# A change to a kernel

A Trainium2 kernel in Tile for eight cores. Each change is traced through the code before it is run; then its result is given, and at the end why.

## The inputs

From the reference program:

~~~python
kernel_name = 'mk_xattn_ffn_d1_seqx_r4_397407'
~~~

The reference program's inputs, by name, type and shape, before any split over the cores:

~~~text
x: bfloat16 [4, 512, 256]
ctx_1024: bfloat16 [4, 512, 256]
mask_BxS2_ff1: bfloat16 [4, 512]
L0_xattn_wq: bfloat16 [256, 256]
L0_xattn_wk: bfloat16 [256, 256]
L0_xattn_wv: bfloat16 [256, 256]
L0_xattn_ln_gamma: bfloat16 [256]
L0_xattn_ln_beta: bfloat16 [256]
L0_xattn_dense_w: bfloat16 [256, 256]
L0_xattn_dense_b: bfloat16 [256]
L0_ffn_gate_w: bfloat16 [8, 256]
L0_ffn_w1: bfloat16 [8, 1024, 256]
L0_ffn_w2: bfloat16 [8, 256, 1024]
~~~

## The kernel

This version passes the check below.

~~~python
import numpy as np
import ml_dtypes
from concourse import mybir, bass
from concourse.libnrt import PhysicalAddress
from concourse.replica_groups import get_dma_mask_from_physical, logical_to_physical_core_id
AF = mybir.ActivationFunctionType
OP = mybir.AluOpType
BF = mybir.dt.bfloat16
F32 = mybir.dt.float32
ALL = [list(range(8))]
AX = mybir.AxisListType
CAP = 96
NU = CAP // 16
TH = CAP
TH0 = 64
TH1 = 80
PIECES = ((0, 1), (1, 3), (4, 2))
GROUPS = ((0, 0, 128, 4), (1, 0, 64, 5), (1, 64, 128, NU))
def input_shard_spec():
    b = ("core_a", "core_b")
    return {
        "ctx_1024": (b, "hbm", None),
        "mask_BxS2_ff1": (b, "hbm"),
    }
def _consts():
    p = np.arange(128)
    blk = (p[:, None] // 16 == p[None, :] // 16).astype(np.float32)
    tri = (p[:, None] < p[None, :]).astype(np.float32)
    iota8 = np.broadcast_to(np.arange(8)[None, :], (128, 8))
    blkq = ((p[:, None] % 32) // 16 == np.arange(32)[None, :] // 16).astype(np.float32)
    iota_ce = np.broadcast_to(np.repeat(np.arange(1, CAP + 1), 8)[None, :], (128, 8 * CAP))
    iota_ce = np.where(iota_ce > TH, -1, iota_ce)
    a, g, m = p // 32, (p // 4) % 8, p % 4
    perm = np.zeros((128, 128))
    perm[p, g * 16 + a * 4 + m] = 1
    sid = 16 * np.arange(NU)[None, :] + p[:, None] // 8 + 1
    return np.concatenate([blkq, iota8, blk, tri, perm, sid, iota_ce], axis=1).astype(ml_dtypes.bfloat16)
NC1 = 32 + 8 + 3 * 128 + NU
def kernel(tc, ins, outs):
    nc = tc.nc
    V, S, G, T, SP = nc.vector, nc.scalar, nc.gpsimd, nc.tensor, nc.sync
    x, ctx, msk = ins["x"], ins["ctx_1024"], ins["mask_BxS2_ff1"]
    wq, wk, wv = ins["L0_xattn_wq"], ins["L0_xattn_wk"], ins["L0_xattn_wv"]
    gam, bet = ins["L0_xattn_ln_gamma"], ins["L0_xattn_ln_beta"]
    dw, db = ins["L0_xattn_dense_w"], ins["L0_xattn_dense_b"]
    gw, w1, w2 = ins["L0_ffn_gate_w"], ins["L0_ffn_w1"], ins["L0_ffn_w2"]
    out = outs[0]
    cd = nc.inline_tensor(_consts(), name="ktable")
    S.preload_act_table_set("natural_log_exp_and_others")
    def rsqrt(out_ap, in_ap, eps, scale=1.0):
        S.activation(out=out_ap, in_=in_ap, func=AF.Ln, scale=scale, bias=eps)
        S.activation(out=out_ap, in_=out_ap, func=AF.Exp, scale=-0.5)
    with (
        tc.sbuf_pool(name="sb", bufs=1) as sb,
        tc.tile_pool(name="wk2", bufs=2) as wp,
        tc.psum_pool(name="ps", bufs=1) as ps,
        tc.manual_schedule(),
    ):
        def tp():
            return ps.tile([128, 1024], BF, name="tp", tag="tp", bufs=2)
        def mm():
            return ps.tile([128, 512], F32, name="mm", tag="mm", bufs=4)
        def sm():
            return ps.tile([128, 512], F32, name="sm", tag="sm", bufs=1)
        cst = sb.tile([128, NC1 + 8 * CAP], BF, name="cst")
        ones = sb.tile([128, 128], BF, name="ones")
        ident_t = sb.tile([128, 128], BF, name="ident")
        fulls = sb.tile([128, 3], BF, name="fulls")
        thr = sb.tile([128, 1], F32, name="thr")
        sid = sb.tile([128, NU], F32, name="sid")
        pa = sb.tile([128, 128], BF, name="pa")
        pb = sb.tile([128, 128], BF, name="pb")
        warm = sb.tile([128, 512], BF, name="warm")
        ctx_s = sb.tile([128, 2, 256], BF, name="ctx_s")
        x_s = sb.tile([128, 2, 256], BF, name="x_s")
        x_r = sb.tile([128, 2, 256], BF, name="x_r")
        wk_s = sb.tile([128, 2, 256], BF, name="wk_s")
        wv_s = sb.tile([128, 2, 256], BF, name="wv_s")
        wq_s = sb.tile([128, 2, 256], BF, name="wq_s")
        dw_s = sb.tile([128, 2, 256], BF, name="dw_s")
        w1_s = sb.tile([128, 8, 256], BF, name="w1_s")
        w2_s = sb.tile([128, 2, 1024], BF, name="w2_s")
        gw_s = sb.tile([8, 256], BF, name="gw_s")
        msk_s = sb.tile([128, 2], BF, name="msk_s")
        gb = sb.tile([128, 2, 256], BF, name="gb")
        db_s = sb.tile([1, 256], BF, name="db_s")
        KVx = sb.tile([128, 4, 2, 128], BF, name="KVx")
        ident = ident_t[:]
        def keep_warm(n):
            p = ps.tile([128, 512], F32, name="wt", tag="wt", bufs=1)
            for _ in range(n):
                T.matmul(p[:], lhsT=warm[:, 0:128], rhs=warm[:], start=True, stop=True)
        pid = SP.partition_id()
        S.dma_start(out=ctx_s[:], in_=ctx[0, :, :].rearrange("(p j) d -> p j d", j=2))
        S.dma_start(out=wk_s[:], in_=wk[:, :].rearrange("(k p) n -> p k n", p=128))
        S.dma_start(out=wv_s[:], in_=wv[:, :].rearrange("(k p) n -> p k n", p=128))
        xv = x[:, :, :].flatten_outer_dims().rearrange("(s k c i) d -> s c k i d", s=2, k=8, c=8)
        for s_ in range(2):
            SP.dma_start(out=x_s[:, s_, :], in_=xv[s_, pid, :, :, :])
        SP.dma_start(out=wq_s[:], in_=wq[:, :].rearrange("(k p) n -> p k n", p=128))
        SP.dma_start(out=dw_s[:], in_=dw[:, :].rearrange("(k p) n -> p k n", p=128))
        SP.dma_start(out=gw_s[:], in_=gw[:, :])
        SP.dma_start(out=db_s[:], in_=db[:].unsqueeze(0))
        SP.dma_start(out=x_r[:], in_=x[:, :, :].flatten_outer_dims().rearrange("(t p c) d -> c p t d", t=2, c=8)[pid, :, :, :])
        SP.dma_start(out=w1_s[:], in_=w1[pid, :, :].rearrange("(t p) d -> p t d", p=128))
        SP.dma_start(out=w2_s[:], in_=w2[pid, :, :].rearrange("(t p) f -> p t f", p=128))
        V.memset(ones[:], 1.0)
        V.memset(warm[:], 0.0)
        V.memset(fulls[:, 0:1], TH / TH0)
        V.memset(fulls[:, 1:2], TH / TH1)
        V.memset(fulls[0:64, 2:3], TH / TH1)
        V.memset(fulls[64:128, 2:3], 0.0)
        V.memset(thr[0:64], TH1 + 0.5)
        V.memset(thr[64:128], TH + 0.5)
        V.memset(pb[:], -1.0 / 256)
        G.affine_select(out=ident, in_=ones[:], pattern=[[-1, 128]], compare_op=OP.is_equal, fill=0.0, base=0, channel_multiplier=1)
        G.memset(KVx[:], 0.0)
        G.dma_start(out=msk_s[:], in_=msk[0, :].rearrange("(p j) -> p j", j=2))
        G.dma_start(out=gb[:, 0, :], in_=gam[:].partition_broadcast(128))
        G.dma_start(out=gb[:, 1, :], in_=bet[:].partition_broadcast(128))
        G.dma_start(out=cst[:, 0:NC1], in_=cd[:, 0:NC1])
        G.dma_start(out=cst[:, NC1:NC1 + 8 * CAP], in_=cd[:, NC1:NC1 + 8 * CAP])
        V.tensor_tensor(out=pa[:], in0=ident, in1=pb[:], op=OP.add)
        blkq = cst[:, 0:32]
        iota8 = cst[:, 32:40]
        blk = cst[:, 40:168]
        tri = cst[:, 168:296]
        perm = cst[:, 296:424]
        iota_ce = cst[:, NC1:NC1 + 8 * CAP]
        keep_warm(5)
        ctxT = sb.tile([128, 2, 256], BF, name="ctxT")
        for k in range(2):
            p = tp()
            for j in range(2):
                T.transpose(p[:, j * 128:(j + 1) * 128], ctx_s[:, j, k * 128:(k + 1) * 128], ident)
            (V.tensor_copy if k else S.copy)(out=ctxT[:, k, :], in_=p[:, 0:256])
        keep_warm(1)
        em = sb.tile([128, 2], F32, name="em")
        em2 = sb.tile([128, 2], F32, name="em2")
        kp = sb.tile([128, 2, 256], BF, name="kp")
        vv = sb.tile([128, 2, 2, 130], BF, name="vv")
        gq = sb.tile([128, 2, 2, 32], BF, name="gq")
        e2x = sb.tile([128, 2], F32, name="e2x")
        mx_x = sb.tile([128, 2], F32, name="mx_x")
        epx = sb.tile([128, 2], F32, name="epx")
        G.tensor_copy(out=em[:], in_=msk_s[:])
        G.tensor_tensor(out=em2[:], in0=em[:], in1=em[:], op=OP.mult)
        for j in range(2):
            G.tensor_copy(out=vv[:, j, :, 128:129], in_=em[:, j:j + 1].unsqueeze(1).broadcast_to([128, 2, 1]))
            G.tensor_copy(out=vv[:, j, :, 129:130], in_=em2[:, j:j + 1].unsqueeze(1).broadcast_to([128, 2, 1]))
        for q in range(4):
            r = slice(q * 32, (q + 1) * 32)
            G.tensor_tensor(
                out=gq[r, :, :, :].rearrange("p g i n -> p (g i) n"),
                in0=gb[r, :, :].rearrange("p g (i n) -> p (g i) n", i=2)[:, :, q * 32:(q + 1) * 32],
                in1=blkq[r, :].unsqueeze(1).broadcast_to([32, 4, 32]), op=OP.mult)
        G.tensor_copy(out=sid[:], in_=cst[:, 424:424 + NU])
        xb = sb.tile([128, 2, 256], BF, name="xb")
        st = sb.tile([128, 2, 2, 6], F32, name="stk")
        mv = sb.tile([128, 2, 2, 2], F32, name="mvk")
        rr = sb.tile([128, 2, 2], F32, name="rrk")
        nm = sb.tile([128, 2, 2], F32, name="nmk")
        kts = [sb.tile([128, 256], BF, name=f"kt{j}") for j in range(2)]
        def project(w, j):
            p = mm()
            for k in range(2):
                T.matmul(p[:, 0:256], lhsT=ctxT[:, k, j * 128:(j + 1) * 128], rhs=(wk_s, wv_s)[w][:, k, :], start=(k == 0), stop=(k == 1))
            V.bn_stats(out=st[:, w, j, :], in_=p[:, 0:256])
            V.bn_aggr(out=mv[:, w, j, :], in_=st[:, w, j, :])
            return p
        w1T = sb.tile([128, 2, 1024], BF, name="w1T")
        w2T = sb.tile([128, 8, 256], BF, name="w2T")
        def w_transposes(n):
            p = ps.tile([128, 1024], BF, name="wt", tag="mm", bufs=4)
            for t in range(8):
                src = w1_s[:, t, n * 128:(n + 1) * 128] if n < 2 else w2_s[:, t % 2, ((n - 2) * 4 + t // 2) * 128:((n - 2) * 4 + t // 2 + 1) * 128]
                T.transpose(p[:, t * 128:(t + 1) * 128], src, ident)
            return p
        def w_evac(p, n, h, E):
            dst = (w1T[:, n, :] if n < 2 else w2T[:, (n - 2) * 4:(n - 1) * 4, :].rearrange("p t d -> p (t d)"))[:, h * 512:(h + 1) * 512]
            (S.copy if E is S else E.tensor_copy)(out=dst, in_=p[:, h * 512:(h + 1) * 512])
        gpf = sb.tile([128, 2, 2], F32, name="gpf")
        stq = sb.tile([128, 2, 6], F32, name="stq")
        mvq = sb.tile([128, 2, 2], F32, name="mvq")
        rsq = sb.tile([128, 2], F32, name="rsq")
        nmq = sb.tile([128, 2], F32, name="nmq")
        qn = [sb.tile([128, 256], BF, name=f"qn{t}") for t in range(2)]
        rd = sb.tile([128, 2], F32, name="rd")
        dwc = [sb.tile([128, 512], BF, name=f"dwc{k}") for k in range(2)]
        dbc = sb.tile([1, 512], BF, name="dbc")
        gc = sb.tile([8, 256], BF, name="gc")
        rg = sb.tile([8, 1], F32, name="rg")
        rb = sb.tile([1, 1], F32, name="rb")
        gT = sb.tile([128, 2, 8], BF, name="gT")
        junk8 = sb.tile([8, 256], BF, name="junk8")
        xT = sb.tile([128, 2, 256], BF, name="xT")
        wq_c = sb.tile([128, 2, 256], BF, name="wq_c")
        pk = [project(0, j) for j in range(2)]
        px = tp()
        for k in range(2):
            for s_ in range(2):
                T.transpose(px[:, (k * 2 + s_) * 128:(k * 2 + s_ + 1) * 128], x_s[:, s_, k * 128:(k + 1) * 128], ident)
        for s_ in range(2):
            junk = wp.tile([128, 256], BF, name="junk")
            S.activation(out=junk[:], in_=x_s[:, s_, :], func=AF.Square, scale=1e-3 / 16, accum_out=e2x[:, s_:s_ + 1])
        pv = [project(1, j) for j in range(2)]
        rsqrt(rr[:, 0, :], mv[:, 0, :, 1], 1e-6)
        S.copy(out=xT[:].rearrange("p k t -> p (k t)"), in_=px[:, 0:512])
        wqp = ps.tile([128, 512], F32, name="wqp", tag="tp", bufs=2)
        for i in range(2):
            for k in range(2):
                T.matmul(wqp[:, i * 256:(i + 1) * 256], lhsT=(pa if i == k else pb)[:], rhs=wq_s[:, k, :], start=(k == 0), stop=(k == 1))
        V.scalar_tensor_tensor(out=nm[:, 0, :], in0=mv[:, 0, :, 0], scalar=-1.0, in1=rr[:, 0, :], op0=OP.mult, op1=OP.mult)
        S.activation(out=kts[0][:], in_=pk[0][:, 0:256], func=AF.Identity, scale=rr[:, 0, 0:1], bias=nm[:, 0, 0:1])
        V.tensor_scalar(out=kts[1][:], in0=pk[1][:, 0:256], scalar1=rr[:, 0, 1:2], scalar2=nm[:, 0, 1:2], op0=OP.mult, op1=OP.add)
        gps = ps.tile([128, 512], F32, name="gps", tag="wt", bufs=1)
        for s_ in range(2):
            for k in range(2):
                T.matmul(gps[:, 4 + s_:5 + s_], lhsT=xT[:, k, s_ * 128:(s_ + 1) * 128], rhs=pb[:, 0:1], start=(k == 0), stop=(k == 1))
        for g in range(2):
            for i in range(2):
                T.matmul(gps[:, g * 2 + i:g * 2 + i + 1], lhsT=gb[0:1, g, i * 128:(i + 1) * 128], rhs=ones[0:1, 0:1], start=True, stop=True)
        S.activation(out=rr[:, 1, :], in_=mv[:, 1, :, 1], func=AF.Ln, bias=1e-6)
        S.activation(out=mx_x[:], in_=gps[:, 4:6], func=AF.Copy, scale=1e-3)
        S.copy(out=gpf[:, 0, :], in_=gps[:, 0:2])
        S.activation(out=gpf[:, 1, :], in_=gps[:, 2:4], func=AF.Copy, bias=1e-6)
        S.activation(out=rr[:, 1, :], in_=rr[:, 1, :], func=AF.Exp, scale=-0.5)
        G.tensor_tensor(out=mx_x[:], in0=mx_x[:], in1=mx_x[:], op=OP.mult)
        G.tensor_tensor(out=epx[:], in0=e2x[:], in1=mx_x[:], op=OP.subtract)
        G.tensor_scalar(out=epx[:], in0=epx[:], scalar1=0.0, scalar2=1e-11, op0=OP.max, op1=OP.add)
        S.copy(out=wq_c[:].rearrange("p k t -> p (k t)"), in_=wqp[:])
        qps = [sm(), ps.tile([128, 512], F32, name="qps1", tag="tp", bufs=2)]
        for s_ in range(2):
            for k in range(2):
                T.matmul(qps[s_][:, 0:256], lhsT=xT[:, k, s_ * 128:(s_ + 1) * 128], rhs=wq_c[:, k, :], start=(k == 0), stop=(k == 1))
        V.tensor_tensor(out=kts[1][:], in0=kts[1][:], in1=gb[:, 0, :], op=OP.mult)
        V.tensor_tensor(out=kts[0][:], in0=kts[0][:], in1=gb[:, 0, :], op=OP.mult)
        V.tensor_tensor(out=rr[:, 1, :], in0=rr[:, 1, :], in1=em2[:], op=OP.mult)
        V.tensor_tensor(out=kts[0][:], in0=kts[0][:], in1=gb[:, 1, :], op=OP.add)
        V.scalar_tensor_tensor(out=nm[:, 1, :], in0=mv[:, 1, :, 0], scalar=-1.0, in1=rr[:, 1, :], op0=OP.mult, op1=OP.mult)
        V.tensor_tensor(out=kts[1][:], in0=kts[1][:], in1=gb[:, 1, :], op=OP.add)
        for j in range(2):
            V.tensor_scalar(out=kp[:, j, :], in0=kts[j][:], scalar1=0.0, scalar2=1e-6, op0=OP.max, op1=OP.add)
        for j in range(2):
            S.activation(out=vv[:, j, :, 0:128], in_=pv[j][:, 0:256].rearrange("p (i n) -> p i n", i=2), func=AF.Identity, scale=rr[:, 1, j:j + 1], bias=nm[:, 1, j:j + 1])
        for s_ in range(2):
            V.bn_stats(out=stq[:, s_, :], in_=qps[s_][:, 0:256])
        for s_ in range(2):
            V.bn_aggr(out=mvq[:, s_, :], in_=stq[:, s_, :])
        kvp = mm()
        for j in range(2):
            for i in range(2):
                T.matmul(kvp[:, i * 130:(i + 1) * 130], lhsT=kp[:, j, i * 128:(i + 1) * 128], rhs=vv[:, j, i, :], start=(j == 0 and i == 0), stop=(j == 1), skip_group_check=True)
        kvv = kvp[:, 0:260].rearrange("p (i n) -> p i n", i=2)
        kvt = sb.tile([128, 2, 32], F32, name="kvt")
        kvb = sb.tile([128, 2, 34], BF, name="kvb")
        for s_ in range(2):
            S.activation(out=rsq[:, s_:s_ + 1], in_=mvq[:, s_, 1:2], func=AF.Ln, bias=epx[:, s_:s_ + 1])
        S.activation(out=rsq[:], in_=rsq[:], func=AF.Exp, scale=-0.5)
        for q in range(4):
            r = slice(q * 32, (q + 1) * 32)
            V.tensor_tensor(out=kvt[r, :, :], in0=kvv[r, :, q * 32:(q + 1) * 32], in1=gq[r, 0, :, :], op=OP.mult)
        V.scalar_tensor_tensor(out=nmq[:], in0=mvq[:, :, 0], scalar=-1.0, in1=rsq[:], op0=OP.mult, op1=OP.mult)
        V.tensor_copy(out=kvb[:, :, 32:34], in_=kvv[:, :, 128:130])
        for i in range(2):
            V.scalar_tensor_tensor(out=kvb[:, i, 0:32], in0=gq[:, 1, i, :], scalar=kvv[:, i, 129:130], in1=kvt[:, i, :], op0=OP.mult, op1=OP.add)
        V.tensor_scalar(out=qn[1][:], in0=qps[1][:, 0:256], scalar1=rsq[:, 1:2], scalar2=nmq[:, 1:2], op0=OP.mult, op1=OP.add)
        ekv = sb.tile([128, 8, 68], BF, name="ekv")
        with tc.collective(replica_groups=ALL, shared_outs=[ekv[:]], sems=1) as cc:
            cc.remote_dma_broadcast_einops(ekv[:], kvb[:].rearrange("p i n -> p (i n)"), remote_sem=cc.sems[0], repeat="R p f -> S p R f")
            cc.wait_inc(cc.sems[0], 16, acquire=[ekv[:]])
        S.activation(out=qn[0][:], in_=qps[0][:, 0:256], func=AF.Identity, scale=rsq[:, 0:1], bias=nmq[:, 0:1])
        for k in range(2):
            junk = wp.tile([128, 256], BF, name="junk")
            S.activation(out=junk[:], in_=dw_s[:, k, :], func=AF.Copy, scale=1.0 / 256, accum_out=rd[:, k:k + 1])
        S.activation(out=junk8[0:1, :], in_=db_s[:], func=AF.Copy, scale=1.0 / 256, accum_out=rb[:])
        G.tensor_scalar(out=dwc[0][:, 0:256], in0=dw_s[:, 0, :], scalar1=rd[:, 0:1], scalar2=None, op0=OP.subtract)
        wt0 = w_transposes(0)
        w_evac(wt0, 0, 0, V)
        pq = [tp(), tp()]
        for s_ in range(2):
            for i in range(2):
                T.transpose(pq[i][:, s_ * 128:(s_ + 1) * 128], qn[s_][:, i * 128:(i + 1) * 128], ident)
        zq = [sb.tile([128, 16, 4, 4], BF, name=f"zq{i}") for i in range(2)]
        q1 = sb.tile([128, 16, 4, 2, 4], BF, name="q1")
        for i in range(2):
            zo, zi = zq[i][:].rearrange("p a b m -> p b m a"), pq[i][:, 0:256].rearrange("p (b m a) -> p b m a", b=4, m=4)
            if i:
                V.tensor_scalar(out=zo, in0=zi, scalar1=gpf[:, 0, i:i + 1], scalar2=gpf[:, 1, i:i + 1], op0=OP.mult, op1=OP.add)
            else:
                S.activation(out=zo, in_=zi, func=AF.Identity, scale=gpf[:, 0, i:i + 1], bias=gpf[:, 1, i:i + 1])
        wt1 = w_transposes(1)
        ek = ekv[:].rearrange("p (b s) (i n) -> p b s i n", b=4, i=2)
        kss = sb.tile([128, 4, 2], F32, name="kss")
        V.tensor_tensor(out=kss[:], in0=ek[:, :, 0, :, 32], in1=ek[:, :, 1, :, 32], op=OP.add)
        for i in (1, 0):
            V.tensor_scalar(out=q1[:].rearrange("p a b h m -> p h (a b) m")[:, i, :, :], in0=zq[i][:].rearrange("p a b m -> p (a b) m"), scalar1=1e-6, scalar2=None, op0=OP.max)
        every = [sb.tile([r1 - r0, 8, 256], BF, name=f"every{g}") for g, (_, r0, r1, _) in enumerate(GROUPS)]
        qs = sb.tile([128, 16, 32], BF, name="qs")
        denp = [sm(), ps.tile([128, 512], F32, name="den1", tag="tp", bufs=2)]
        nump = mm()
        den = sb.tile([128, 512], F32, name="den")
        att = sb.tile([128, 512], BF, name="att")
        attr = sb.tile([128, 2, 16, 16], BF, name="attr")
        attT = sb.tile([128, 2, 2, 128], BF, name="attT")
        w_evac(wt0, 0, 1, S)
        def spread(h):
            V.tensor_tensor(
                out=qs[:, h * 8:(h + 1) * 8, :].rearrange("p a (g m) -> p a g m", m=4),
                in0=q1[:, h * 8:(h + 1) * 8].rearrange("p a b h m -> p a (b h) m"),
                in1=kss[:].rearrange("p b h -> p (b h)").unsqueeze(1).unsqueeze(3).broadcast_to([128, 8, 8, 4]), op=OP.mult)
        def den_sum(h):
            T.matmul(denp[h][:, 0:256], lhsT=blk, rhs=qs[:, h * 8:(h + 1) * 8, :].rearrange("p a g -> p (a g)"), start=True, stop=True)
        spread(0)
        for q in range(4):
            r = slice(q * 32, (q + 1) * 32)
            (G if q >= 2 else V).tensor_tensor(out=KVx[r, :, :, q * 32:(q + 1) * 32], in0=ek[r, :, 0, :, 0:32], in1=ek[r, :, 1, :, 0:32], op=OP.add)
        spread(1)
        for k in range(2):
            if k:
                G.tensor_scalar(out=dwc[k][:, 0:256], in0=dw_s[:, k, :], scalar1=rd[:, k:k + 1], scalar2=None, op0=OP.subtract)
            G.tensor_tensor(out=dwc[k][:, 256:512], in0=dwc[k][:, 0:256], in1=gb[:, 0, :], op=OP.mult)
        G.tensor_tensor(out=xb[:], in0=x_r[:], in1=gb[:, 1, :].unsqueeze(1).broadcast_to([128, 2, 256]), op=OP.add)
        G.memset(every[0][:], 0.0)
        den_sum(0)
        V.tensor_scalar(out=dbc[:, 0:256], in0=db_s[:], scalar1=rb[:], scalar2=None, op0=OP.subtract)
        w_evac(wt1, 1, 0, V)
        V.tensor_tensor(out=dbc[:, 256:512], in0=dbc[:, 0:256], in1=gb[0:1, 0, :], op=OP.mult)
        nv = nump[:].rearrange("p (a b h m) -> p a b h m", a=16, b=4, h=2)
        for b in range(4):
            for i in range(2):
                T.matmul(nv[:, :, b, i, :], lhsT=KVx[:, b, i, :], rhs=q1[:, :, b, i, :], start=True, stop=True)
        den_sum(1)
        wt2 = w_transposes(2)
        for h in range(2):
            S.activation(out=den[:, h * 256:(h + 1) * 256], in_=denp[h][:, 0:256], func=AF.Ln, bias=1e-6)
            S.activation(out=den[:, h * 256:(h + 1) * 256], in_=den[:, h * 256:(h + 1) * 256], func=AF.Exp, scale=-1.0)
        w_evac(wt1, 1, 1, S)
        wt3 = w_transposes(3)
        ops = [sm(), mm()]
        pt = [tp(), tp()]
        for h in range(2):
            V.tensor_tensor(out=att[:, h * 256:(h + 1) * 256], in0=nump[:, h * 256:(h + 1) * 256], in1=den[:, h * 256:(h + 1) * 256], op=OP.mult)
            V.transpose(out=attr[:, :, h * 8:(h + 1) * 8, :].rearrange("p h a e -> p a h e"), in_=att[:, h * 256:(h + 1) * 256])
        def attT_half(h):
            for j in range(2):
                T.transpose(pt[h][:, j * 128:(j + 1) * 128], attr[:, j, h * 8:(h + 1) * 8, :].rearrange("p a e -> p (a e)"), perm)
            (V.tensor_copy if h else S.copy)(
                out=attT[:, h, :, :].rearrange("p t (x l m) -> p l (t x) m", l=2, m=4),
                in_=pt[h][:, 0:256].rearrange("p (l x m) -> p l x m", l=2, m=4))
        T.matmul(ops[0][:], lhsT=ones[0:1, :], rhs=dbc[:], start=True, stop=False)
        attT_half(0)
        T.matmul(ops[1][:], lhsT=ones[0:1, :], rhs=dbc[:], start=True, stop=False)
        w_evac(wt2, 2, 0, S)
        w_evac(wt2, 2, 1, S)
        S.activation(out=junk8[:], in_=gw_s[:], func=AF.Copy, scale=1.0 / 256, accum_out=rg[:])
        attT_half(1)
        T.matmul(ops[0][:], lhsT=attT[:, 0, 0, :], rhs=dwc[0][:], start=False, stop=False)
        T.matmul(ops[1][:], lhsT=attT[:, 0, 1, :], rhs=dwc[0][:], start=False, stop=False)
        w_evac(wt3, 3, 0, V)
        x2 = sb.tile([128, 2, 256], BF, name="x2")
        x2T = sb.tile([128, 2, 256], BF, name="x2T")
        lp = sm()
        so = sb.tile([128, 2], F32, name="so")
        p2 = [tp(), tp()]
        for t in range(2):
            T.matmul(ops[t][:], lhsT=attT[:, 1, t, :], rhs=dwc[1][:], start=False, stop=True)
        so2 = sb.tile([128, 6], F32, name="so2")
        so3 = sb.tile([128, 2, 2], F32, name="so3")
        junk = wp.tile([128, 256], BF, name="junk")
        S.activation(out=junk[:], in_=ops[0][:, 0:256], func=AF.Square, scale=1.0 / 16, accum_out=so3[:, 0, 1:2])
        V.bn_stats(out=so2[:], in_=ops[1][:, 0:256])
        V.bn_aggr(out=so3[:, 1, :], in_=so2[:])
        V.tensor_scalar(out=gc[:], in0=gw_s[:], scalar1=rg[:], scalar2=None, op0=OP.subtract)
        for t in range(2):
            rsqrt(so[:, t:t + 1], so3[:, t, 1:2], 1e-6)
            V.scalar_tensor_tensor(out=x2[:, t, :], in0=ops[t][:, 256:512], scalar=so[:, t:t + 1], in1=xb[:, t, :], op0=OP.mult, op1=OP.add)
        w_evac(wt3, 3, 1, S)
        keep_warm(5)
        gTp = ps.tile([128, 1024], BF, name="gTp", tag="wt", bufs=1)
        for k in range(2):
            T.transpose(gTp[:, k * 8:(k + 1) * 8], gc[:, k * 128:(k + 1) * 128], ident[0:8, 0:8])
        S.copy(out=gT[:].rearrange("p k e -> p (k e)"), in_=gTp[:, 0:16])
        for t in range(2):
            for k in range(2):
                T.transpose(p2[t][:, k * 128:(k + 1) * 128], x2[:, t, k * 128:(k + 1) * 128], ident)
            S.copy(out=x2T[:, :, t * 128:(t + 1) * 128], in_=p2[t][:, 0:256].rearrange("p (k n) -> p k n", k=2))
        for t in range(2):
            for k in range(2):
                T.matmul(lp[:, t * 8:(t + 1) * 8], lhsT=x2T[:, k, t * 128:(t + 1) * 128], rhs=gT[:, k, :], start=(k == 0), stop=(k == 1))
        xn3 = sb.tile([128, 2, 256], BF, name="xn3")
        rs3 = sb.tile([128, 2], F32, name="rs3")
        st3 = sb.tile([128, 2, 6], F32, name="st3")
        mv3 = sb.tile([128, 2, 2], F32, name="mv3")
        for t in range(2):
            V.bn_stats(out=st3[:, t, :], in_=x2[:, t, :])
        for t in range(2):
            V.bn_aggr(out=mv3[:, t, :], in_=st3[:, t, :])
        rsqrt(rs3[:], mv3[:, :, 1], 1e-5)
        mx = sb.tile([128, 2, 8], F32, name="mx")
        lg = lp[:, 0:16].rearrange("p (t e) -> p t e", t=2)
        ix = sb.tile([128, 2, 8], mybir.dt.uint32, name="ix")
        oh = sb.tile([128, 2, 2, 8], BF, name="oh")
        mask = sb.tile([128, 2, 8], BF, name="mask")
        pm = sb.tile([128, 2, 8], BF, name="pm")
        for t in range(2):
            V.max(out=mx[:, t, :], in_=lg[:, t, :])
        for t in range(2):
            V.max_index(out=ix[:, t, :], in_max=mx[:, t, :], in_values=lg[:, t, :])
        dl = sb.tile([128, 2], F32, name="dl")
        ee = sb.tile([128, 2], F32, name="ee")
        g1 = sb.tile([128, 2, 2], F32, name="g1")
        og = sb.tile([128, 2, 2, 8], BF, name="og")
        pmr = sb.tile([128, 2, 16, 8], BF, name="pmr")
        gtr = sb.tile([128, 2, 16, 8], BF, name="gtr")
        G.tensor_tensor(out=dl[:], in0=mx[:, :, 1], in1=mx[:, :, 0], op=OP.subtract)
        for t in range(2):
            S.activation(out=ee[:, t:t + 1], in_=dl[:, t:t + 1], func=AF.Exp, scale=rs3[:, t:t + 1])
        V.tensor_tensor(
            out=oh[:], in0=iota8.unsqueeze(1).unsqueeze(1).broadcast_to([128, 2, 2, 8]),
            in1=ix[:, :, 0:2].unsqueeze(3).broadcast_to([128, 2, 2, 8]), op=OP.is_equal)
        V.tensor_tensor(out=mask[:], in0=oh[:, :, 0, :], in1=oh[:, :, 1, :], op=OP.add)
        G.tensor_scalar(out=g1[:, :, 0], in0=ee[:], scalar1=1.0, scalar2=None, op0=OP.add)
        for t in range(2):
            V.tensor_scalar(out=xn3[:, t, :], in0=x2[:, t, :], scalar1=mv3[:, t, 0:1], scalar2=rs3[:, t:t + 1], op0=OP.subtract, op1=OP.mult)
        keep_warm(4)
        pp = sm()
        for n, (lhsT, t) in enumerate(((tri, 0), (ones[:], 0), (tri, 1))):
            o = 8 * (n > 0)
            for r in range(2):
                T.matmul(pp[:, o:o + 8], lhsT=lhsT, rhs=oh[:, t, r, :], start=(n < 2 and r == 0), stop=(n != 1 and r == 1))
        V.scalar_tensor_tensor(out=pm[:].rearrange("p t e -> p (t e)"), in0=pp[:, 0:16], scalar=1.0, in1=mask[:].rearrange("p t e -> p (t e)"), op0=OP.add, op1=OP.mult)
        S.copy(out=pmr[:], in_=pm[:].unsqueeze(2).broadcast_to([128, 2, 16, 8]))
        cpp = ps.tile([128, 512], F32, name="cpp", tag="tp", bufs=2)
        for o, c, t, first, last in ((0, ones[:, 0:1], 0, True, False), (0, ones[:, 0:1], 1, False, True), (8, fulls[:, 0:1], 0, True, True),
                                     (16, fulls[:, 1:2], 0, True, False), (16, fulls[:, 2:3], 1, False, True)):
            T.matmul(cpp[0:1, o:o + 8], lhsT=c, rhs=mask[:, t, :], start=first, stop=last)
        keep_warm(3)
        sel = sb.tile([128, 2, 8 * CAP], BF, name="sel")
        def select(n):
            c0, c1 = PIECES[n][0] * 128, (PIECES[n][0] + PIECES[n][1]) * 128
            for t in range(2):
                if t or n < 2:
                    V.tensor_tensor(
                        out=sel[:, t, c0:c1].rearrange("p (c e) -> p c e", e=8), in0=iota_ce[:, c0:c1].rearrange("p (c e) -> p c e", e=8),
                        in1=pm[:, t, :].unsqueeze(1).broadcast_to([128, (c1 - c0) // 8, 8]), op=OP.is_equal)
        cmx = sb.tile([1, 8], F32, name="cmx")
        cmi = sb.tile([1, 1], mybir.dt.int32, name="cmi")
        xs = [sb.tile([128, 8, 2, 16 * w], BF, name=f"xs{n}") for n, (_, w) in enumerate(PIECES)]
        xr = [sb.tile([128, 8, 2, 16 * w], BF, name=f"xr{n}") for n, (_, w) in enumerate(PIECES)]
        with tc.collective(replica_groups=ALL, shared_outs=[r[:] for r in xr], sems=3) as cc:
            select(0)
            select(1)
            V.reciprocal(out=g1[:, :, 0], in_=g1[:, :, 0])
            G.tensor_tensor(out=g1[:, :, 1], in0=ee[:], in1=g1[:, :, 0], op=OP.mult)
            G.tensor_tensor(
                out=og[:].rearrange("p t s e -> p (t s) e"), in0=oh[:].rearrange("p t s e -> p (t s) e"),
                in1=g1[:].rearrange("p t s -> p (t s)").unsqueeze(2).broadcast_to([128, 4, 8]), op=OP.mult)
            G.tensor_tensor(
                out=gtr[:], in0=og[:, :, 0, :].unsqueeze(2).broadcast_to([128, 2, 16, 8]),
                in1=og[:, :, 1, :].unsqueeze(2).broadcast_to([128, 2, 16, 8]), op=OP.add)
            for n, (u, w) in enumerate(PIECES):
                if n == 1:
                    select(2)
                if n == 2:
                    V.max(out=cmx[:], in_=cpp[0:1, 0:24])
                    V.tensor_copy(out=cmi[:], in_=cmx[:, 0:1])
                for k in range(2):
                    p = mm()
                    for t in (0, 1) if n < 2 else (1,):
                        T.matmul(p[:, 0:128 * w], lhsT=xn3[:, t, k * 128:(k + 1) * 128], rhs=sel[:, t, u * 128:(u + w) * 128], start=(t == 0 or n == 2), stop=(t == 1))
                    (V.tensor_copy if k else S.copy)(out=xs[n][:, :, k, :], in_=p[:, 0:128 * w].rearrange("p (c e) -> p e c", e=8))
                cc.remote_dma_broadcast_einops(
                    xr[n][:].rearrange("p r k c -> p r (k c)"), xs[n][:].rearrange("p r k c -> p r (k c)"),
                    remote_sem=cc.sems[n], rearrange="R p S f -> S p R f")
                cc.wait_inc(cc.sems[n], 16, acquire=[xr[n][:]])
        most = nc.values_load(cmi[:], min_val=0, max_val=256)
        tb = ps.tile([128, 512], F32, name="tb", tag="wt", bufs=1)
        for o, src in ((0, pmr), (256, gtr)):
            for t in range(2):
                T.matmul(tb[:, o + t * 128:o + (t + 1) * 128], lhsT=src[:, t, :, :].rearrange("p c e -> p (c e)"), rhs=ident, start=True, stop=True)
        tbs = sb.tile([128, 512], BF, name="tbs")
        S.copy(out=tbs[:], in_=tb[:])
        cT = sb.tile([128, 2, NU, 128], BF, name="cT")
        def weigh(t, u):
            V.scalar_tensor_tensor(
                out=cT[:, t, u, :], in0=tbs[:, t * 128:(t + 1) * 128], scalar=sid[:, u:u + 1],
                in1=tbs[:, 256 + t * 128:256 + (t + 1) * 128], op0=OP.is_equal, op1=OP.mult)
        for g in (1, 2):
            G.memset(every[g][:], 0.0)
        ys = sb.tile([128, NU, 256], BF, name="ys")
        yr = sb.tile([128, NU, 256], BF, name="yr")
        fin = [sb.tile([r1 - r0, 256], BF, name=f"fin{g}") for g, (_, r0, r1, _) in enumerate(GROUPS)]
        def overflow():
            go = sb.tile([128, 2, 8], F32, name="go")
            xoT = sb.tile([128, 2, 256], BF, name="xoT")
            V.tensor_scalar(out=go[:, 0, :], in0=pm[:, 0, :], scalar1=TH0 + 0.5, scalar2=None, op0=OP.is_gt)
            V.tensor_scalar(out=go[:, 1, :], in0=pm[:, 1, :], scalar1=thr[:], scalar2=None, op0=OP.is_gt)
            V.tensor_tensor(out=go[:], in0=go[:], in1=gtr[:, :, 0, :], op=OP.mult)
            acc = sb.tile([128, 2, 256], F32, name="acc")
            V.tensor_copy(out=acc[:], in_=x2[:])
            for t in range(2):
                p = tp()
                for k in range(2):
                    T.transpose(p[:, k * 128:(k + 1) * 128], xn3[:, t, k * 128:(k + 1) * 128], ident)
                V.tensor_copy(out=xoT[:, :, t * 128:(t + 1) * 128], in_=p[:, 0:256].rearrange("p (k n) -> p k n", k=2))
            with tc.For_i(0, 8) as e:
                u1 = wp.tile([128, 8, 256], BF, name="u1")
                u2 = wp.tile([128, 2, 1024], BF, name="u2")
                u1T = wp.tile([128, 2, 1024], BF, name="u1T")
                u2T = wp.tile([128, 8, 256], BF, name="u2T")
                ho = wp.tile([128, 8, 256], BF, name="ho")
                SP.dma_start(out=u1[:], in_=w1[e, :, :].rearrange("(t p) d -> p t d", p=128))
                S.dma_start(out=u2[:], in_=w2[e, :, :].rearrange("(t p) f -> p t f", p=128))
                for n in range(4):
                    p = tp()
                    for t in range(8):
                        src = u1[:, t, n * 128:(n + 1) * 128] if n < 2 else u2[:, t % 2, ((n - 2) * 4 + t // 2) * 128:((n - 2) * 4 + t // 2 + 1) * 128]
                        T.transpose(p[:, t * 128:(t + 1) * 128], src, ident)
                    (V.tensor_copy if n % 2 else S.copy)(out=u1T[:, n, :] if n < 2 else u2T[:, (n - 2) * 4:(n - 1) * 4, :].rearrange("p t d -> p (t d)"), in_=p[:])
                for t in range(8):
                    p = mm()
                    for k in range(2):
                        T.matmul(p[:, 0:256], lhsT=u1T[:, k, t * 128:(t + 1) * 128], rhs=xoT[:, k, :], start=(k == 0), stop=(k == 1))
                    S.activation(out=ho[:, t, :], in_=p[:, 0:256], func=AF.Relu)
                for s_ in range(2):
                    p = mm()
                    for t in range(8):
                        T.matmul(p[:, 0:256], lhsT=ho[:, t, s_ * 128:(s_ + 1) * 128], rhs=u2T[:, t, :], start=(t == 0), stop=(t == 7))
                    V.scalar_tensor_tensor(out=acc[:, s_, :], in0=p[:, 0:256], scalar=go[:, s_, bass.ds(e, 1)], in1=acc[:, s_, :], op0=OP.mult, op1=OP.add)
            V.tensor_copy(out=x2[:], in_=acc[:])
        with tc.collective(replica_groups=ALL, shared_outs=[yr[:]] + [e[:] for e in every], sems=8) as cc:
            def ret(n, u0, u1):
                cc.remote_dma_broadcast_einops(
                    yr[:, u0:u1, :].rearrange("p u d -> p (u d)"), ys[:, u0:u1, :].rearrange("p u d -> p (u d)"),
                    remote_sem=cc.sems[n], rearrange="R (S c) f -> S (c R) f", sizes={"c": 16})
                cc.wait_inc(cc.sems[n], 16, acquire=[yr[:, u0:u1, :]])
            hT = [sb.tile([128, 8, w, 128], BF, name=f"hT{n}") for n, (_, w) in enumerate(PIECES)]
            def layer1(n):
                w = PIECES[n][1]
                for t in range(8):
                    p = mm()
                    for k in range(2):
                        T.matmul(
                            p[:, 0:128 * w].rearrange("p (u r c) -> p u r c", r=8, c=16), lhsT=w1T[:, k, t * 128:(t + 1) * 128],
                            rhs=xr[n][:, :, k, :].rearrange("p r (u c) -> p u r c", c=16), start=(k == 0), stop=(k == 1))
                    dst = hT[n][:, t, :, :].rearrange("p u c -> p (u c)")
                    if t % 2 == 0:
                        S.activation(out=dst, in_=p[:, 0:128 * w], func=AF.Relu)
                    else:
                        V.tensor_scalar(out=dst, in0=p[:, 0:128 * w], scalar1=0.0, scalar2=None, op0=OP.max)
            def layer2(u, E):
                p = mm()
                n = max(n for n, (u0, _) in enumerate(PIECES) if u0 <= u)
                for t in range(8):
                    T.matmul(p[:, 0:256], lhsT=hT[n][:, t, u - PIECES[n][0], :], rhs=w2T[:, t, :], start=(t == 0), stop=(t == 7))
                (S.copy if E is S else E.tensor_copy)(out=ys[:, u, :], in_=p[:, 0:256])
            layer1(0)
            layer1(1)
            with tc.If(most > TH):
                overflow()
            for u in range(4):
                weigh(0, u)
            fp = [sm(), ps.tile([128, 512], F32, name="fp1", tag="tp", bufs=2), ps.tile([128, 512], F32, name="fp2", tag="tp", bufs=2)]
            ov = out[:, :, :].flatten_outer_dims().rearrange("(t p c) d -> t p c d", t=2, c=8)
            def combine(g, u0, u1):
                t, r0, r1, nu = GROUPS[g]
                if u0 == 0 and t:
                    T.matmul(fp[g][0:r1 - r0, 0:256], lhsT=ident[:, r0:r1], rhs=x2[:, t, :], start=True, stop=False)
                for u in range(u0, u1):
                    T.matmul(fp[g][0:r1 - r0, 0:256], lhsT=cT[:, t, u, r0:r1], rhs=yr[:, u, :], start=(u == 0 and t == 0), stop=(u == nu - 1))
            def deliver(n, g):
                for arm in tc.SwitchCoreId([mybir.EngineType.Pool]):
                    me = arm.logical % 8
                    chip = [logical_to_physical_core_id(arm.logical - me + k, arm.node_id_4) for k in range(8)]
                    masks = [get_dma_mask_from_physical(k, chip[0]) for k in chip]
                    to = PhysicalAddress.from_phys(chip[0], node_id=arm.node_id_4)
                    cc.remote_dma(
                        every[g][:, me, :], fin[g][:], remote_sem=cc.sems[n], local_sem=cc.sems[7],
                        pid=to.pnc, routing_id=to.rid, dma_engine_mask=masks[me])
                    if me == 0:
                        cc.wait_inc(cc.sems[n], sum(bin(k).count("1") for k in masks), acquire=[every[g][:]])
                    if g == 2:
                        cc.wait_inc(cc.sems[7], 3 * bin(masks[me]).count("1"), acquire_for_writing=[f[:] for f in fin], block_collective=True)
            layer2(0, V)
            for u in range(3):
                weigh(1, u)
            layer2(1, S)
            ret(0, 0, 2)
            layer2(2, V)
            for u in range(3, 6):
                weigh(1, u)
            layer2(3, S)
            ret(1, 2, 4)
            layer1(2)
            combine(0, 0, 4)
            V.tensor_tensor(out=fin[0][:], in0=fp[0][:, 0:256], in1=x2[:, 0, :], op=OP.add)
            deliver(4, 0)
            layer2(4, V)
            ret(2, 4, 5)
            SP.dma_start(out=ov[0, 0:64], in_=every[0][0:64, :, :])
            SP.dma_start(out=ov[0, 64:128], in_=every[0][64:128, :, :])
            layer2(5, S)
            ret(3, 5, 6)
            combine(1, 0, 5)
            V.tensor_copy(out=fin[1][:], in_=fp[1][0:64, 0:256])
            combine(2, 0, 5)
            deliver(5, 1)
            SP.dma_start(out=ov[1, 0:64], in_=every[1][:])
            combine(2, 5, 6)
            S.copy(out=fin[2][:], in_=fp[2][0:64, 0:256])
            deliver(6, 2)
            SP.dma_start(out=ov[1, 64:128], in_=every[2][:])
~~~

## The check

Each version is built for the chip and then run in the instruction-level simulator with its race detector on. The run must end, and the outputs must be finite and agree with the reference within bounds. A version can fail by a data race, a semaphore race, a deadlock, NaN or inf, wrong values, a read of memory that it has not written, or a refusal by the build. The simulator fills memory that was never written with NaN and refuses most reads of bytes that still belong to an earlier tile. Tile gives a tile its slot at its first write; tiles of one tag take their slots in the order in which the code first writes them, while other ready work may be reordered; a deadlock over slots is found when the kernel is built.

## Change 1, to the kernel above

~~~diff
--- before.py
+++ after.py
@@ -170,9 +170,10 @@
             return p
         w1T = sb.tile([128, 2, 1024], BF, name="w1T")
         w2T = sb.tile([128, 8, 256], BF, name="w2T")
-        def w_transposes(n):
-            p = ps.tile([128, 1024], BF, name="wt", tag="mm", bufs=4)
-            for t in range(8):
+        def w_transposes(n, p=None, t0=0, t1=8):
+            if p is None:
+                p = ps.tile([128, 1024], BF, name="wt", tag="mm", bufs=4)
+            for t in range(t0, t1):
                 src = w1_s[:, t, n * 128:(n + 1) * 128] if n < 2 else w2_s[:, t % 2, ((n - 2) * 4 + t // 2) * 128:((n - 2) * 4 + t // 2 + 1) * 128]
                 T.transpose(p[:, t * 128:(t + 1) * 128], src, ident)
             return p
@@ -273,7 +274,6 @@
         for k in range(2):
             junk = wp.tile([128, 256], BF, name="junk")
             S.activation(out=junk[:], in_=dw_s[:, k, :], func=AF.Copy, scale=1.0 / 256, accum_out=rd[:, k:k + 1])
-        S.activation(out=junk8[0:1, :], in_=db_s[:], func=AF.Copy, scale=1.0 / 256, accum_out=rb[:])
         G.tensor_scalar(out=dwc[0][:, 0:256], in0=dw_s[:, 0, :], scalar1=rd[:, 0:1], scalar2=None, op0=OP.subtract)
         wt0 = w_transposes(0)
         w_evac(wt0, 0, 0, V)
@@ -290,6 +290,7 @@
             else:
                 S.activation(out=zo, in_=zi, func=AF.Identity, scale=gpf[:, 0, i:i + 1], bias=gpf[:, 1, i:i + 1])
         wt1 = w_transposes(1)
+        wt2 = w_transposes(2, None, 0, 4)
         ek = ekv[:].rearrange("p (b s) (i n) -> p b s i n", b=4, i=2)
         kss = sb.tile([128, 4, 2], F32, name="kss")
         V.tensor_tensor(out=kss[:], in0=ek[:, :, 0, :, 32], in1=ek[:, :, 1, :, 32], op=OP.add)
@@ -304,6 +305,7 @@
         attr = sb.tile([128, 2, 16, 16], BF, name="attr")
         attT = sb.tile([128, 2, 2, 128], BF, name="attT")
         w_evac(wt0, 0, 1, S)
+        S.activation(out=junk8[0:1, :], in_=db_s[:], func=AF.Copy, scale=1.0 / 256, accum_out=rb[:])
         def spread(h):
             V.tensor_tensor(
                 out=qs[:, h * 8:(h + 1) * 8, :].rearrange("p a (g m) -> p a g m", m=4),
@@ -323,6 +325,7 @@
         G.tensor_tensor(out=xb[:], in0=x_r[:], in1=gb[:, 1, :].unsqueeze(1).broadcast_to([128, 2, 256]), op=OP.add)
         G.memset(every[0][:], 0.0)
         den_sum(0)
+        w_transposes(2, wt2, 4, 8)
         V.tensor_scalar(out=dbc[:, 0:256], in0=db_s[:], scalar1=rb[:], scalar2=None, op0=OP.subtract)
         w_evac(wt1, 1, 0, V)
         V.tensor_tensor(out=dbc[:, 256:512], in0=dbc[:, 0:256], in1=gb[0:1, 0, :], op=OP.mult)
@@ -331,7 +334,6 @@
             for i in range(2):
                 T.matmul(nv[:, :, b, i, :], lhsT=KVx[:, b, i, :], rhs=q1[:, :, b, i, :], start=True, stop=True)
         den_sum(1)
-        wt2 = w_transposes(2)
         for h in range(2):
             S.activation(out=den[:, h * 256:(h + 1) * 256], in_=denp[h][:, 0:256], func=AF.Ln, bias=1e-6)
             S.activation(out=den[:, h * 256:(h + 1) * 256], in_=den[:, h * 256:(h + 1) * 256], func=AF.Exp, scale=-1.0)
@@ -474,11 +476,11 @@
                     xr[n][:].rearrange("p r k c -> p r (k c)"), xs[n][:].rearrange("p r k c -> p r (k c)"),
                     remote_sem=cc.sems[n], rearrange="R p S f -> S p R f")
                 cc.wait_inc(cc.sems[n], 16, acquire=[xr[n][:]])
-        most = nc.values_load(cmi[:], min_val=0, max_val=256)
         tb = ps.tile([128, 512], F32, name="tb", tag="wt", bufs=1)
         for o, src in ((0, pmr), (256, gtr)):
             for t in range(2):
                 T.matmul(tb[:, o + t * 128:o + (t + 1) * 128], lhsT=src[:, t, :, :].rearrange("p c e -> p (c e)"), rhs=ident, start=True, stop=True)
+        most = nc.values_load(cmi[:], min_val=0, max_val=256)
         tbs = sb.tile([128, 512], BF, name="tbs")
         S.copy(out=tbs[:], in_=tb[:])
         cT = sb.tile([128, 2, NU, 128], BF, name="cT")
@@ -486,8 +488,6 @@
             V.scalar_tensor_tensor(
                 out=cT[:, t, u, :], in0=tbs[:, t * 128:(t + 1) * 128], scalar=sid[:, u:u + 1],
                 in1=tbs[:, 256 + t * 128:256 + (t + 1) * 128], op0=OP.is_equal, op1=OP.mult)
-        for g in (1, 2):
-            G.memset(every[g][:], 0.0)
         ys = sb.tile([128, NU, 256], BF, name="ys")
         yr = sb.tile([128, NU, 256], BF, name="yr")
         fin = [sb.tile([r1 - r0, 256], BF, name=f"fin{g}") for g, (_, r0, r1, _) in enumerate(GROUPS)]
@@ -556,9 +556,11 @@
                     T.matmul(p[:, 0:256], lhsT=hT[n][:, t, u - PIECES[n][0], :], rhs=w2T[:, t, :], start=(t == 0), stop=(t == 7))
                 (S.copy if E is S else E.tensor_copy)(out=ys[:, u, :], in_=p[:, 0:256])
             layer1(0)
-            layer1(1)
             with tc.If(most > TH):
                 overflow()
+            for g in (1, 2):
+                G.memset(every[g][:], 0.0)
+            layer1(1)
             for u in range(4):
                 weigh(0, u)
             fp = [sm(), ps.tile([128, 512], F32, name="fp1", tag="tp", bufs=2), ps.tile([128, 512], F32, name="fp2", tag="tp", bufs=2)]
~~~

### Trace

1. The hunks, in order.
 - `w_transposes` gains `p`, `t0`, `t1`; tag `mm`.
 - The `rb` reduction on ScalarE (writes `junk8[0:1]`, `rb`) moves behind `w_evac(wt0, 0, 1, S)`.
 - `wt2` is written in two halves, t = 0..3 after `wt1` and t = 4..7 after `den_sum(0)`; its old line after `den_sum(1)` goes.
 - `most = nc.values_load(cmi[:], ...)` moves behind the four `tb` matmuls (tag `wt`).
 - The Pool memsets of `every[1]` and `every[2]` move from before the second collective to inside it, behind the `If`.
 - `layer1(1)` moves behind the `If` and those memsets.

2. Helper. `w_transposes(2, None, 0, 4)` allocates one [128, 1024] BF tile, 2048 bytes per partition, one bank, and writes columns 0..511. `w_transposes(2, wt2, 4, 8)` writes 512..1023. The source expression for n = 2 gives, at t = 0, `w2_s[:, 0, 0:128]`; at t = 3, `w2_s[:, 1, 128:256]`; at t = 7, `w2_s[:, 1, 384:512]`. The eight calls are the same as before. Other callers pass only n and get 0..8.

3. Question: does splitting the bank spoil accumulation state? Between the halves PE runs `den_sum(0)`, which writes `denp[0]`, tag `sm`, another bank. The Trainium skill's PSUM page states that a two-byte transpose never accumulates and overwrites; the runs are even and 4-byte aligned. Both halves precede `w_evac(wt2, 2, 0, S)`. Nothing is lost.

4. Question: does the new order of tag `mm` deadlock? The first writes are pk0, pk1, pv0, pv1, kvp, wt0, wt1, wt2, nump, wt3, ops[1]. With four slots, if they are freed in that order, kvp follows pk0, wt0 follows pk1, wt1 follows pv0, wt2 follows pv1, nump follows kvp, wt3 follows wt0, ops[1] follows wt1. By the next `mm` tile after ops[1], wt2 too has been read out, by two ScalarE copies printed well before. Every wait points backward, so there is no slot cycle.

5. `w2_s` for the earlier transposes is the last SP load and depends on nothing computed; PE waits for it under Tile. No unwritten read.

6. `rb`. The writer now follows `w_evac(wt0, 0, 1, S)`; the only reader is `V.tensor_scalar(out=dbc[:, 0:256], ... scalar1=rb[:]`, still later in the text. `junk8` is next written whole by the same engine, behind it. This closes on the printed order.

7. `values_load`. `cmi` is written in the n == 2 trip, before either position. The `tb` matmuls read `pmr` (ScalarE), `gtr` (Pool) and `ident`, none depending on `most`. The only reader is `tc.If(most > TH)`, later. `tb` takes the `wt` slot after the `keep_warm(3)` tile, already used. Closed.

8. `layer1(1)` behind `overflow()`. It reads `xr[1]`, acquired by the first collective, and `w1T`; it writes `hT[1]`. `overflow` writes `acc`, `x2`, `go`, `xoT` and its loop tiles, none of which `layer1(1)` touches. In `layer1(0)` the eight `mm` tiles each have a reader before the `If`. First reader of `hT[1]` is `layer2(1, S)`, later. Closed.

9. The memsets. The collective is entered with `shared_outs=[yr[:]] + [e[:] for e in every]`. In the old text all three `every` tiles had been zeroed before that line, so entry could hand them to peers already settled. Now only `every[0]` is. On logical core 0 the zeroing of `every[1]` and `every[2]` is a local write to memory already offered to remote writers.

10. The remote writers are `cc.remote_dma(every[g][:, me, :], fin[g][:], remote_sem=cc.sems[n], ...)` on all eight cores, aimed at `chip[0]`. For g = 1, core 5 writes core 0's `every[1][:, 5, :]`, inside the bytes of `G.memset(every[1][:], 0.0)`. The local `cc.wait_inc(cc.sems[n], ..., acquire=[every[g][:]])` orders only core 0's later reads; it does not hold core 5's write back until the memset has ended.

11. Question: does some other chain hold core 5 back? Its `deliver(5, 1)` needs `combine(1, 0, 5)`, which reads `yr[:, 4, :]`, which needs core 0's `ret(2, 4, 5)`. That send reads `ys[:, 4, :]`, written by VectorE from PE. On core 0 neither reads `every`, so no data dependency leads from the memset to the send. If the send sits on the Pool queue, it is issued after the memset; its issuing engine is not printed.

12. Is issue after the memset enough? The Trainium skill's GPSIMD page says consecutive Pool instructions are no barrier between the eight Q7 cores, and completion gates only what waits on that instruction's semaphore. The memset of `every[1]` covers 64 partitions, four Q7 cores; descriptor generation runs on a pair. So queue position alone does not establish completion of the memset, although in time it is long done: `layer1(1)`, five `layer2` calls and several returns lie between.

13. The same holds for `every[2]`, with `ret(3, 5, 6)` and `deliver(6, 2)`. On cores 1..7 the memset has no remote writer, and the local store `SP.dma_start(out=ov[1, 0:64], in_=every[1][:])` follows it under Tile, so no NaN arises there.

14. Weighing. Slots, transposes, `rb`, `most` and the moved layer close. What stays open is the zeroing of shared outputs after entry to the collective: core 0's memset and the peers' deliveries overlap in bytes, and no printed wait carries the memset's completion to a peer. Its timing makes wrong values unlikely, so a detector of unordered accesses would be the first to object. The uncertain side is whether Pool order plus the `ret` semaphores counts as an ordering. The forecast is a data race, with moderate confidence.

Verdict before the run: it fails with a data race (chance of passing: 42 in 100).

### Result

The version failed with a data race.

~~~text
concourse.bass_interp.WorkerRaceCondition: Worker process crashed during simulation: 1 (exit code 1)
Worker 1 raised bass_rust.RaceCondition: Multi-core race on every1_372: prior op issued by core 0, current op issued by core 0 (detected on core 0)
WRITE(every1_372) without proper synchronization with prior op WRITE(every1_372) which is core 0 Pool instruction #40, but this WRITE is only synchronized with core 0 Pool instructions through #39.
Prior Instruction I-789 :  PL Memset wait:S[DMAHOSTGEN2_88]>=32 out=[dt.bfloat16@every1_372_set:[[2048, 64], [1, 2048]]] mode=Const constant=0  update:S[Pool_88]++1 layer=timed_kernel
Current Instruction I-1538 :  PL RemoteDMAHostgenTriggerAnt wait:S[monotonic_255]>=R[Pool_monotonic_255_cnt] out=[dt.bfloat16@every1_372_set:[[2048, 64], [1, 256]]] in=[dt.bfloat16@fin1_622_set:[[256, 64], [1, 256]]] local_sem_update=SyncUpdate(sync_type='semaphore', id=104, ant_name='collective_3_88', update_mode='sem-add-imm', update_value=16, update_reg=None) dma_engine_masks=[65535] alu_ops=[0] n_srcs=[1] n_dsts=[1] dst_core_ids=[4] dst_routing_ids=[0] dst_write_sems=[102] dst_write_sem_names=['collective_1_88'] src_core_ids=[256] src_read_sems=[256] src_read_sem_names=['']  layer=timed_ke [cut]
Prior Instruction Traceback:
File "kernel.py", line 562, in kernel
G.memset(every[g][:], 0.0)
Current Instruction Traceback:
File "kernel.py", line 610, in kernel
deliver(5, 1)
File "kernel.py", line 580, in deliver
cc.remote_dma(
~~~

## Trying a fix

Steps 9 and 10 found it. Pool #40, `G.memset(every[g][:], 0.0)`, meets core 0's own `deliver(5, 1)`, ordered through #39 only, on `every1_372`. Both memsets, `every[2]`'s too, must precede collective entry, whose handover of `shared_outs` orders them before every sender. The message is cut.

~~~diff
--- before.py
+++ after.py
@@ -489,4 +489,6 @@
                 out=cT[:, t, u, :], in0=tbs[:, t * 128:(t + 1) * 128], scalar=sid[:, u:u + 1],
                 in1=tbs[:, 256 + t * 128:256 + (t + 1) * 128], op0=OP.is_equal, op1=OP.mult)
+        for g in (1, 2):
+            G.memset(every[g][:], 0.0)
         ys = sb.tile([128, NU, 256], BF, name="ys")
         yr = sb.tile([128, NU, 256], BF, name="yr")
@@ -559,6 +561,4 @@
             with tc.If(most > TH):
                 overflow()
-            for g in (1, 2):
-                G.memset(every[g][:], 0.0)
             layer1(1)
             for u in range(4):
~~~

Both memsets again stand before the second collective is entered, as in the passing kernel, so the handover of `shared_outs` covers them. The split `wt2`, the later `rb` and `values_load` and `layer1(1)` behind the `If` stay. No tile or semaphore count changes. A fault later than `deliver(5, 1)` could still be hidden, but the moved layer, its slots and the register load closed in the trace, so a pass is likely. Chance of passing: 94 in 100.

The patched version passed the check.

The run confirms that zeroing before entry cures this fault; no run on a chip was made. It gives up the memsets' later place; the rest of the change stays and passed together, no hunk proven alone. The forecast's "second collective" is the third: the first carries `ekv`, the second `xr`. "must precede" is wider than the run: another order that completes the memsets before the sends was not tried. `every[2]` was mended without a reported pair.

## Why change 1 failed

The case turns on the rule that the message bears out: an earlier place on the same Pool queue does not count as completion of the memset. Before the change, the zeroing stood ahead of the entry to the collective that shares `every`, and that entry protected it. The later `cc.wait_inc(cc.sems[n], ...)` cannot help, because it stands behind the send, executes nothing itself and orders this core's later accesses to the acquired buffer.

On a chip, nothing printed shows harm, since two layers, six `layer2` calls and the returns separate the memset from this send, so only the checker objects.

The trace in hindsight. Steps 9 and 10 decided it.

Step 10 is false in "orders only core 0's later reads": `acquire=` orders this core's later reads and writes. Its example was core 5's write; the message names core 0's own send, which the step's "all eight cores" includes.

Step 11 left a send's engine open; the message prints PL for `deliver`'s trigger, while that of `ret` stays unprinted. Step 14's open question whether Pool order suffices is settled by the checker for core 0's own send: it does not. No pair with a peer's send was reported. Step 13's second case, `every[2]`, was never reported as a race; the patched version zeroes it before entry too.

Steps 1 and 8 miscount the collectives: the first carries `ekv`, `xr[1]` is acquired in the second, and the memsets moved from before the third to inside it. The order of first writes, source indices and partition count recount correctly.

To carry over. When a local initialisation of a collective's `shared_outs` buffer moves inside the collective, check that something carries its completion to every remote send into those bytes, this core's own included; a place earlier on the same Pool queue did not satisfy the detector here.
